# A change to a kernel

A Trainium2 kernel in Tile for eight cores. Each change is traced through the code before it is run; then its result is given, and at the end why.

## The inputs

From the reference program:

~~~python
kernel_name = 'mk_conv_preact_d1_conv_nchw384_a99822'
~~~

The reference program's inputs, by name, type and shape, before any split over the cores:

~~~text
x: bfloat16 [128, 384, 14, 14]
L0_conv_qw: bfloat16 [256, 384]
L0_conv_qb: bfloat16 [256]
L0_conv_q_s: bfloat16 [256]
L0_conv_q_t: bfloat16 [256]
L0_conv_kw: bfloat16 [256, 384]
L0_conv_kb: bfloat16 [256]
L0_conv_k_s: bfloat16 [256]
L0_conv_k_t: bfloat16 [256]
L0_conv_vw: bfloat16 [1024, 384]
L0_conv_vb: bfloat16 [1024]
L0_conv_v_s: bfloat16 [1024]
L0_conv_v_t: bfloat16 [1024]
L0_conv_lvw: bfloat16 [1024, 3, 3]
L0_conv_lvb: bfloat16 [1024]
L0_conv_lv_s: bfloat16 [1024]
L0_conv_lv_t: bfloat16 [1024]
L0_conv_th1w: bfloat16 [8, 8]
L0_conv_th1b: bfloat16 [8]
L0_conv_th2w: bfloat16 [8, 8]
L0_conv_th2b: bfloat16 [8]
L0_conv_ab: bfloat16 [8, 196]
L0_conv_pw: bfloat16 [384, 1024]
L0_conv_pb: bfloat16 [384]
L0_conv_p_s: bfloat16 [384]
L0_conv_p_t: bfloat16 [384]
~~~

## The kernel

This version passes the check below. Parts that the changes do not touch are left out, as marked.

~~~python
from concourse import mybir
import concourse.bass as bass
from concourse.masks import make_identity
from concourse.libnrt import PhysicalAddress
from concourse.replica_groups import get_dma_mask_from_physical
dt = mybir.dt
ACT = mybir.ActivationFunctionType
ALU = mybir.AluOpType
AX = mybir.AxisListType
GROUPS = [list(range(8))]
SCALE = 32 ** -0.5
NB = 16
NPAIR = NB // 2
# ... lines 14 to 18 left out
        pa = PhysicalAddress.from_rid_pnc(arm.pa.rid, pnc, arm.node_id_4)
        if pa.to_logical() == want:
            return pa
    raise ValueError("rank not on the chip")
def kernel(tc, ins, outs):
    nc = tc.nc
    bf, f32 = dt.bfloat16, dt.float32
    PE, DVE, SC, PL = nc.tensor, nc.vector, nc.scalar, nc.gpsimd
    P = {k.replace("L0_conv_", ""): v for k, v in ins.items()}
    out = outs[0]
    from contextlib import ExitStack
    with ExitStack() as es:
        cp = es.enter_context(tc.sbuf_pool(name="const", bufs=1))
        wk = es.enter_context(tc.sbuf_pool(name="work", bufs=2))
        pmm = es.enter_context(tc.psum_pool(name="pmm", bufs=8))
        plg = po = pmm
# ... lines 35 to 41 stand in the diff
        wp = tp_.tile([128, 3, 1024], bf, name="wp")
        vecs = {}
        ET = mybir.EngineType
        es.enter_context(tc.manual_schedule(engines={ET.PE, ET.DVE, ET.Activation, ET.Pool}))
        msd = tc.manual_schedule(engines={ET.SP})
        msd.__enter__()
        def vload(eng, nm, n):
            t = tp_.tile([128, n], bf, name="v_" + nm)
            eng.dma_start(out=t[:], in_=P[nm].rearrange("(m p) -> p m", p=128))
            vecs[nm] = t
        def vloads(eng, nms, n):
            for nm in nms:
                vload(eng, nm, n)
        th1T = tp_.tile([8, 8], bf, name="th1T")
        th2T = tp_.tile([8, 8], bf, name="th2T")
        th1r = tp_.tile([1, 8], bf, name="th1r")
        abt = tp_.tile([8, 14, 14], bf, name="abt")
        kron = cp.tile([113, 112], bf, name="kron")
# ... lines 60 to 86 stand in the diff
                nc.sync.dma_start(
                    out=vec2[8 * i + 4 * q:8 * i + 4 * q + 4, :, :],
                    in_=P[nm].rearrange("(q T r c) -> q r T c", q=2, T=4, r=4)[q])
        for p in range(3, NPAIR):
            nc.sync.dma_start(out=xtile[p][:], in_=xv[:, 2 * p:2 * p + 2, :])
        identf = cp.tile([128, 128], f32, name="identf")
        make_identity(nc, identf[:])
        onesg = cp.tile([128, 128], f32, name="onesg")
        PL.memset(onesg[:], 0.25)
        og = onesg[:].rearrange("p (a b) -> p a b", b=4)
        PL.affine_select(out=og, in_=og, compare_op=ALU.is_ge, fill=0.0, base=0,
                         pattern=[[-4, 32], [0, 4]], channel_multiplier=1)
        PL.affine_select(out=og, in_=og, compare_op=ALU.is_ge, fill=0.0, base=3,
                         pattern=[[4, 32], [0, 4]], channel_multiplier=-1)
# ... lines 101 to 127 stand in the diff
        wqkT = cp.tile([128, 3, 512], bf, name="wqkT")
        wvT = cp.tile([128, 3, 1024], bf, name="wvT")
        def wtrans(dst, src_m, m, eng, rhs=None):
            tp = mm_tile([128, 3, 128], bf if rhs is None else f32)
            s3 = src_m[:, m, :].rearrange("p (c t) -> p t c", t=3)
            for t in range(3):
                if rhs is None:
                    PE.transpose(tp[:, t, :], s3[:, t, :], ident[:])
                else:
                    PE.matmul(tp[:, t, :], s3[:, t, :], rhs, start=True, stop=True)
            return lambda: eng(dst[:, :, 128 * m:128 * m + 128], tp[:])
        def stats_a(p):
            st = wk.tile([128, 2, 2, 6], f32, name="st")
            ag = wk.tile([128, 2, 2], f32, name="ag")
            for s in range(2):
                for h in range(2):
                    DVE.bn_stats(st[:, s, h, :], xtile[p][:, s, 294 * h:294 * h + 294])
            for s in range(2):
                DVE.bn_aggr(ag[:, s, :], st[:, s, :, :].rearrange("p a b -> p (a b)"))
            sq = wk.tile([128, 2], f32, name="sq")
            DVE.tensor_tensor(sq[:], ag[:, :, 0], ag[:, :, 0], ALU.mult)
            DVE.tensor_tensor(ag[:, :, 1], ag[:, :, 1], sq[:], ALU.add)
            return ag
        def stats_m(ag):
# ... lines 152 to 158 stand in the diff
            DVE.tensor_tensor(ve[:], gs[:, :, 0], gs[:, :, 0], ALU.mult)
# ... lines 160 to 197 stand in the diff
            sc_[nm] = cp.tile([128, 2], f32, name=f"s{nm}")
            be[nm] = cp.tile([128, 2], f32, name=f"b{nm}")
# ... lines 200 to 245 stand in the diff
        wt = tp_.tile([128, 8, 9], f32, name="wt")
        def wd_prep():
            DVE.tensor_tensor(wt[:], lvw[:], vecs["lv_s"][:].unsqueeze(2).broadcast_to([128, 8, 9]), ALU.mult)
            for b in range(4):
                DVE.tensor_copy(i32[32 * b:32 * b + 32, :], identf[32 * b:32 * b + 32, 32 * b:32 * b + 32])
        def wd_mk(T):
            PL.tensor_tensor(Wd[:, T, :, :], wt[:, T, :].unsqueeze(2).broadcast_to([128, 9, 32]),
                             i32[:].unsqueeze(1).broadcast_to([128, 9, 32]), ALU.mult)
        def lb_prep():
            vp2 = mm_tile([128, 24], bf)
            PE.transpose(vp2[:], vec2[:].rearrange("p a b -> p (a b)"), ident[0:24, 0:24])
            v2T = tp_.tile([128, 24], f32, name="v2T")
            DVE.tensor_copy(v2T[:], vp2[:])
            DVE.tensor_tensor(lbe[:], v2T[:, 0:8], v2T[:, 8:16], ALU.mult)
            DVE.tensor_tensor(lbe[:], lbe[:], v2T[:, 16:24], ALU.add)
        pbe = cp.tile([128, 3], f32, name="pbe")
        pbf = tp_.tile([128, 3, 3], f32, name="pbf")
        pwT = cp.tile([128, 8, 3, 128], bf, name="pwT")
        wpp = tp_.tile([128, 3, 8, 128], bf, name="wpp")
        def pw_prep():
            DVE.tensor_copy(pbf[:], pbv[:])
            DVE.tensor_tensor(pbe[:], pbf[:, 0, :], pbf[:, 1, :], ALU.mult)
            DVE.tensor_tensor(pbe[:], pbe[:], pbf[:, 2, :], ALU.add)
        def pw_scale(t, q):
            PL.tensor_scalar(wpp[:, t, 4 * q:4 * q + 4, :].rearrange("p r (T c) -> p r T c", c=32),
                             wp[:, t, 512 * q:512 * q + 512].rearrange("p (T r c) -> p r T c", r=4, c=32),
                             pbf[:, 1, t:t + 1], 1.0, ALU.mult, ALU.mult)
        def pw_block(k):
            tp = mm_tile([128, 3, 128], bf)
            for t in range(3):
                PE.transpose(tp[:, t, :], wpp[:, t, k, :], ident[:])
            return lambda: (SC.copy if k % 2 else DVE.tensor_copy)(pwT[:, k, :, :], tp[:])
        st_ = {}
        light = []
        def a_units(p):
            vpd = Vp[p % 2]
            d = st_.setdefault(p, {})
            d["vp"] = vpd
            def proj(w, m):
                ps = mm_tile([128, 2, 196])
                for t in range(3):
                    PE.matmul(ps[:], w[:, t, 128 * m:128 * m + 128], d["xn"][:, :, 196 * t:196 * t + 196],
                              start=(t == 0), stop=(t == 2))
                return ps
            def qk(m):
                if m == 0:
                    d["q"] = e1.tile([128, 2, 2, 196], bf, name="q_sb")
                    d["k"] = wk.tile([128, 2, 2, 196], bf, name="k_sb")
                    d["Qs"] = wk.tile([128, 2, 28, 8, 14], bf, name="Qs")
# ... lines 295 to 315 stand in the diff
                return lambda: SC.activation(vpd[:, m, :, 1:15, 1:15], ps[:].rearrange("p s (a b) -> p s a b", b=14), ACT.Identity,
                                             bias=be["v"][:, m:m + 1])
            def vt(j):
                if j == 0:
                    d["VT"] = wk.tile([112, 2, 2, 8, 128], bf, name="VT")
                s, jb = j // 2, j % 2
# ... lines 322 to 328 stand in the diff
            return U, V, W
        def b_qk(p, n):
            d = st_[p]
            s, i2 = n // 7, n % 7
            if n == 0:
                d["A2T"] = wk.tile([112, 2, 14, 2, 112], bf, name="A2T")
            if i2 == 0:
                d["nmx", s] = wk.tile([112, 14], f32, name="nmx")
                d["rsm", s] = wk.tile([112, 14], f32, name="rsm")
                d["kS", s] = wk.tile([113, 14, 112], bf, name="kS")
            lg = plg.tile([112, 2, 196], f32, name="lg", tag="mm")
            z = wk.tile([112, 2, 196], f32, name="z")
            Pt, nmx, rsm = Pb[(2 * p + s) % NPB], d["nmx", s], d["rsm", s]
            for u in range(2):
                iy = 2 * i2 + u
                for kt in range(2):
                    PE.matmul(lg[:, u, :], d["Qs"][:, kt, 14 * s + iy, :, :].rearrange("p a b -> p (a b)"), d["k"][:, kt, s, :],
                              start=(kt == 0), stop=(kt == 1))
            return lambda: b_soft(p, n, lg, z, Pt, nmx, rsm)
        def b_soft(p, n, lg, z, Pt, nmx, rsm):
            i2 = n % 7
            for u in range(2):
                iy = 2 * i2 + u
                DVE.tensor_tensor_reduce(z[:, u, :], lg[:, u, :],
                                         D2[:, 13 - iy:27 - iy, :].rearrange("p a b -> p (a b)"),
                                         1.0, 3.0e38, ALU.add, ALU.min, nmx[:, iy:iy + 1])
            for u in range(2):
                iy = 2 * i2 + u
                SC.activation(Pt[0:112, iy, :, 1:15], z[:, u, :].rearrange("p (a b) -> p a b", b=14), ACT.Exp,
                              bias=nmx[:, iy:iy + 1], scale=-1.0, accum_out=rsm[:, iy:iy + 1])
        def b_norm(p, n):
            d = st_[p]
            s, i2 = n // 7, n % 7
            rvt = rv[(2 * p + s) % NPB]
            DVE.reciprocal(rvt[0:112, 2 * i2:2 * i2 + 2], d["rsm", s][:, 2 * i2:2 * i2 + 2])
            for u in range(2):
                iy = 2 * i2 + u
                PL.tensor_scalar(d["kS", s][:, iy, :], kron[:], rvt[:, iy:iy + 1], 1.0, ALU.mult, ALU.mult)
        def b_mix(p, n):
            d = st_[p]
            s, i2 = n // 7, n % 7
            Pt = Pb[(2 * p + s) % NPB]
            mx = mm_tile([112, 2, 2, 112])
            for u in range(2):
                iy = 2 * i2 + u
# ... lines 374 to 389 stand in the diff
                            PE.matmul(ob[r][32 * T:32 * T + 32, :, :].rearrange("p s (a b) -> p s a b", b=14),
# ... lines 391 to 399 stand in the diff
                                PE.matmul(ob[r][32 * T:32 * T + 32, s, :].rearrange("p (a b) -> p a b", b=14),
                                          VT[:, s, jb, 4 * q + T, 32 * r:32 * r + 32],
# ... lines 402 to 408 stand in the diff
                        else:
                            DVE.tensor_scalar(o_sb[:, k, :, :], ob[r][:], lbe[:, k:k + 1], 0.0, ALU.add, ALU.max)
                return ev
            def pj(t):
                if t == 0:
                    d["y"] = evt[p % 2][:, 0, :, :]
                    open_gather(p, 1)
                y = d["y"]
                ps = mm_tile([128, 2, 196])
                for k in range(8):
                    PE.matmul(ps[:], pwT[:, k, t, :], d["o"][:, k, :, :], start=(k == 0), stop=(k == 7))
                def ev():
                    DVE.scalar_tensor_tensor(y[:, :, 196 * t:196 * t + 196], ps[:], pbe[:, t:t + 1],
                                             xtile[p][:, :, 196 * t:196 * t + 196], ALU.add, ALU.add)
# ... lines 423 to 438 stand in the diff
                            PE.matmul(ob[r][32 * T:32 * T + 32, :, :].rearrange("p s (a b) -> p s a b", b=14),
                                      Wd[32 * r:32 * r + 32, 4 * q + T, t, :],
                                      vpd[32 * r:32 * r + 32, 4 * q + T, :, dy:dy + 14, dx:dx + 14],
                                      start=(t == 0), stop=(t == 8), tile_position=(32 * r, 32 * T), skip_group_check=True)
# ... lines 443 to 450 stand in the diff
            def av(q):
                if q == 0:
                    e["o"] = e1.tile([128, 8, 196], bf, name="o_s")
                ob = [po.tile([128, 196], f32, name=f"os{r}", tag="mm") for r in range(4)]
                for r in range(4):
                    PE.matmul(ob[r][:], ident[:], d["cs"][:, 4 * q + r, s, :], start=True, stop=False, skip_group_check=True)
                for r in range(4):
                    for jb in range(2):
                        for T in range(4):
                            PE.matmul(ob[r][32 * T:32 * T + 32, :].rearrange("p (a b) -> p a b", b=14),
                                      d["VT"][:, s, jb, 4 * q + T, 32 * r:32 * r + 32],
                                      d["A2T"][:, s, :, jb, 14 * (4 * q + T):14 * (4 * q + T) + 14],
                                      start=False, stop=(jb == 1), tile_position=(0, 32 * T), skip_group_check=True)
                for r in range(4):
                    k = 4 * q + r
                    if r % 2 == 0:
                        SC.activation(e["o"][:, k, :], ob[r][:], ACT.Relu, bias=lbe[:, k:k + 1])
                    else:
                        DVE.tensor_scalar(e["o"][:, k, :], ob[r][:], lbe[:, k:k + 1], 0.0, ALU.add, ALU.max)
            def pj(t):
                if "y" not in d:
                    d["y"] = evt[p % 2][:, 0, :, :]
                    open_gather(p, 3)
                ps = mm_tile([128, 196])
                for k in range(8):
                    PE.matmul(ps[:], pwT[:, k, t, :], e["o"][:, k, :], start=(k == 0), stop=(k == 7))
                DVE.scalar_tensor_tensor(d["y"][:, s, 196 * t:196 * t + 196], ps[:], pbe[:, t:t + 1],
                                         xtile[p][:, s, 196 * t:196 * t + 196], ALU.add, ALU.add)
            return [F(1200, av, q) for q in range(2)], [F(800, pj, t) for t in range(3)]
# ... lines 480 to 484 left out
        def send(p, parts):
            ev, cc = evt[p % 2], col["cc"]
            flat = ev[:].rearrange("p r s f -> p r (s f)")
            for arm in tc.SwitchCoreId([ET.Pool, ET.SP], n=256):
                root, r = chip_core(arm, 0), arm.logical % 8
                if r:
                    for i, (lo, hi) in enumerate(parts):
                        cc.remote_dma(flat[:, r, lo:hi], flat[:, 0, lo:hi], remote_sem=cc.sems[i], pid=root.pnc,
                                      routing_id=root.rid, dma_engine_mask=get_dma_mask_from_physical(arm.pa.phys, root.phys))
                    continue
                cc.wait_entry_barrier(synchronizes=[])
                inc = sum(get_dma_mask_from_physical(chip_core(arm, k).phys, root.phys).bit_count() for k in range(1, 8))
                for i, (lo, hi) in enumerate(parts):
                    cc.wait_inc(cc.sems[i], inc, acquire=[flat[:, :, lo:hi]])
                for lo, hi in parts:
                    for s in range(2):
                        a, b = max(lo, 588 * s), min(hi, 588 * s + 588)
                        if a < b:
                            nc.sync.dma_start(out=ov[:, :, 2 * p + s, a - 588 * s:b - 588 * s], in_=flat[:, :, a:b])
# ... lines 504 to 526 stand in the diff
                h["ag"] = stats_a(p)
# ... lines 528 to 535 stand in the diff
            nslots = 14 if p < NPAIR else 5
            units = []
            plan = None
            if p == 0:
# ... lines 540 to 579 stand in the diff
            def flush(keep=0):
                while len(pend) > keep:
                    pend.pop(0)()
            def emit(u):
                e_ = u[1]()
                flush()
                if e_:
                    pend.append(e_)
            for n in range(nslots):
                es_ = []
                if G < ntot:
                    es_.append(b_qk(G // 14, G % 14))
                if 1 <= G <= ntot:
                    b_norm((G - 1) // 14, (G - 1) % 14)
                flush()
                if 3 <= G < ntot + 3:
# ... lines 596 to 602 stand in the diff
                if plan is not None:
                    for u in plan[n]:
                        emit(u)
                else:
                    while ui < len(units) and done + units[ui][0] / 2 <= total * (n + 1) / nslots:
                        emit(units[ui])
                        done += units[ui][0]
                        ui += 1
            while ui < len(units):
                emit(units[ui])
                ui += 1
            flush()
            while light:
                light.pop(0)()
            if p == 0:
# ... lines 618 to 620 left out
                evt = [el.tile([128, 8, 2, 588], bf, name=f"ev{i}") for i in range(2)]
        send(NPAIR - 1, [(0, 588), (588, 980), (980, 1176)])
~~~

## The check

Each version is built for the chip and then run in the instruction-level simulator with its race detector on. The run must end, and the outputs must be finite and agree with the reference within bounds. A version can fail by a data race, a semaphore race, a deadlock, NaN or inf, wrong values, a read of memory that it has not written, or a refusal by the build. The simulator fills memory that was never written with NaN and refuses most reads of bytes that still belong to an earlier tile. Tile gives a tile its slot at its first write; tiles of one tag take their slots in the order in which the code first writes them, while other ready work may be reordered; a deadlock over slots is found when the kernel is built.

## Change 1, to the kernel above

~~~diff
--- before.py
+++ after.py
@@ -35,7 +35,11 @@
         e1 = es.enter_context(tc.sbuf_pool(name="e1", bufs=1))
         es2 = ExitStack()
         tp_ = es2.enter_context(tc.sbuf_pool(name="setup", bufs=1))
+        o196 = tp_.tile([1, 196], bf, name="o196")
+        DVE.memset(o196[:], 1.0)
         xv = P["x"].rearrange("s (p t) h w -> p s (t h w)", t=3)
+        NPB = 2
+        Pb = [cp.tile([113, 14, 14, 16], bf, name=f"Pb{i}") for i in range(NPB)]
         xtile = [cp.tile([128, 2, 588], bf, name=f"x{p}") for p in range(NPAIR)]
         wq = tp_.tile([128, 4, 384], bf, name="wq")
         wv = tp_.tile([128, 8, 384], bf, name="wv")
@@ -60,27 +64,30 @@
         lvw = tp_.tile([128, 8, 9], bf, name="lvw")
         pbv = tp_.tile([128, 3, 3], bf, name="pbv")
         vec2 = tp_.tile([24, 4, 32], bf, name="vec2")
+        nc.gpsimd.dma_start(out=th1T[:], in_=P["th1w"].rearrange("g h -> h g"))
+        nc.gpsimd.dma_start(out=abt[:], in_=P["ab"].rearrange("h (y x) -> h y x", x=14))
+        nc.gpsimd.dma_start(out=th1r[:], in_=P["th1b"].rearrange("(o g) -> o g", o=1))
         nc.sync.dma_start(out=xtile[0][:, 0, :], in_=xv[:, 0, :])
         nc.scalar.dma_start(out=xtile[0][:, 1, :], in_=xv[:, 1, :])
+        vloads(nc.scalar, ("k_s", "kb", "k_t"), 2)
+        vload(nc.scalar, "v_s", 8)
         nc.sync.dma_start(out=wq[:, 0:2, :], in_=P["qw"].rearrange("(m p) c -> p m c", p=128))
-        nc.sync.dma_start(out=th1T[:], in_=P["th1w"].rearrange("g h -> h g"))
         vloads(nc.sync, ("q_s", "qb", "q_t"), 2)
         nc.sync.dma_start(out=wq[:, 2:4, :], in_=P["kw"].rearrange("(m p) c -> p m c", p=128))
-        nc.sync.dma_start(out=abt[:], in_=P["ab"].rearrange("h (y x) -> h y x", x=14))
-        nc.sync.dma_start(out=th1r[:], in_=P["th1b"].rearrange("(o g) -> o g", o=1))
-        vloads(nc.sync, ("k_s", "kb", "k_t"), 2)
         nc.sync.dma_start(out=wv[:], in_=P["vw"].rearrange("(m p) c -> p m c", p=128))
-        vloads(nc.sync, ("v_s",), 8)
         nc.sync.dma_start(out=th2T[:], in_=P["th2w"].rearrange("g h -> h g"))
         nc.sync.dma_start(out=kron[112:113, :].rearrange("p (g i) -> p g i", i=14),
                           in_=P["th2b"].rearrange("(o g i) -> o g i", o=1, i=1).broadcast_to([1, 8, 14]))
         vloads(nc.sync, ("vb", "v_t"), 8)
+        for i in range(NPB):
+            nc.sync.dma_start(out=Pb[i][112:113, :, :, 1:15].rearrange("p a b c -> p (a b) c"),
+                              in_=o196[:, 0:14].unsqueeze(1).broadcast_to([1, 196, 14]))
         nc.sync.dma_start(out=xtile[1][:], in_=xv[:, 2:4, :])
+        for i, nm in enumerate(("pb", "p_s", "p_t")):
+            nc.sync.dma_start(out=pbv[:, i, :], in_=P[nm].rearrange("(p t) -> p t", t=3))
+        nc.sync.dma_start(out=wp[:], in_=P["pw"].rearrange("(p t) c -> p t c", t=3))
         nc.sync.dma_start(out=lvw[:], in_=P["lvw"].rearrange("(m p) a b -> p m (a b)", p=128))
         vload(nc.sync, "lv_s", 8)
-        nc.sync.dma_start(out=wp[:], in_=P["pw"].rearrange("(p t) c -> p t c", t=3))
-        for i, nm in enumerate(("pb", "p_s", "p_t")):
-            nc.sync.dma_start(out=pbv[:, i, :], in_=P[nm].rearrange("(p t) -> p t", t=3))
         nc.sync.dma_start(out=xtile[2][:], in_=xv[:, 4:6, :])
         for i, nm in enumerate(("lvb", "lv_s", "lv_t")):
             for q in range(2):
@@ -101,27 +108,18 @@
         mhalf = cp.tile([128, 2], f32, name="mhalf")
         PL.memset(mhalf[:], -0.5)
         Vp = [cp.tile([128, 8, 2, 16, 16], bf, name=f"Vp{i}") for i in range(2)]
-        NPB = 2
-        Pb = [cp.tile([113, 14, 14, 16], bf, name=f"Pb{i}") for i in range(NPB)]
         rv = [cp.tile([113, 14], f32, name=f"rv{i}") for i in range(NPB)]
         ident = cp.tile([128, 128], bf, name="ident")
-        one = cp.tile([128, 1], f32, name="one")
-        DVE.memset(one[:], 1.0)
-        def ones_row(i):
-            SC.activation(Pb[i][96:113, :, :, 1:15].rearrange("p a b c -> p (a b) c"),
-                          one[96:113, :].unsqueeze(2).broadcast_to([17, 196, 14]), ACT.Copy)
         def pads(i, eng):
             eng.memset(Pb[i][:, :, :, 0:16:15], 0.0)
         def vpads(i, eng):
             eng.memset(Vp[i][:, :, :, 0:16:15, :], 0.0)
             eng.memset(Vp[i][:, :, :, 1:15, 0:16:15], 0.0)
-        ones_row(0)
         L14 = tp_.tile([8, 14, 8, 14], bf, name="L14")
         DVE.memset(L14[:], 0.0)
-        o196 = tp_.tile([1, 196], bf, name="o196")
-        DVE.memset(o196[:], 1.0)
         for i in range(NPB):
             DVE.memset(rv[i][96:113, :], 1.0)
+        vpads(0, DVE)
         DVE.tensor_copy(ident[:], identf[:])
         def mm_tile(shape, d=f32, name="mm"):
             return pmm.tile(shape, d, name=name, tag="mm")
@@ -152,7 +150,7 @@
             gp = mm_tile([128, 4])
             PE.matmul(gp[:], onesg[:], ag[:].rearrange("p a b -> p (a b)"), start=True, stop=True)
             return gp
-        def stats_b(p, gp, eng, m3=None):
+        def stats_b(gp):
             gs = wk.tile([128, 2, 2], f32, name="gs")
             DVE.tensor_copy(gs[:].rearrange("p a b -> p (a b)"), gp[:])
             ve = wk.tile([128, 2], f32, name="ve")
@@ -160,38 +158,21 @@
             DVE.scalar_tensor_tensor(ve[:], gs[:, :, 1], 1e-5, ve[:], ALU.add, ALU.subtract)
             rs = wk.tile([128, 2], f32, name="grs")
             PL.tensor_tensor(rs[:], ve[:], mhalf[:], ALU.pow)
-            if m3:
-                for kt in range(2):
-                    DVE.tensor_scalar(th1s[:, kt, :], m3[kt][:], -SCALE, None, ALU.mult)
+            return gs, rs
+        def stats_x(p, gs, rs):
             nm = wk.tile([128, 2], f32, name="gnm")
             DVE.scalar_tensor_tensor(nm[:], gs[:, :, 0], -1.0, rs[:], ALU.mult, ALU.mult)
             xn = wk.tile([128, 2, 588], bf, name="xn")
             for s in range(2):
-                eng.tensor_scalar(xn[:, s, :], xtile[p][:, s, :], rs[:, s:s + 1], nm[:, s:s + 1],
-                                  ALU.mult, ALU.add)
+                DVE.tensor_scalar(xn[:, s, :], xtile[p][:, s, :], rs[:, s:s + 1], nm[:, s:s + 1], ALU.mult, ALU.add)
             return xn
-        def stats(p):
-            return stats_b(p, stats_a(p), PL)
         ind14 = tp_.tile([8, 8, 14], bf, name="ind14")
         ind32 = tp_.tile([8, 8, 32], bf, name="ind32")
         sel14 = tp_.tile([14, 8, 14], bf, name="sel14")
-        DVE.tensor_copy(ind32[:], ident[0:8, 0:8].unsqueeze(2).broadcast_to([8, 8, 32]))
-        DVE.tensor_copy(ind14[:], ident[0:8, 0:8].unsqueeze(2).broadcast_to([8, 8, 14]))
-        DVE.tensor_copy(sel14[:], ident[0:14, 0:14].unsqueeze(1).broadcast_to([14, 8, 14]))
-        vpads(0, DVE)
-        gp0 = stats_m(stats_a(0))
+        absym = tp_.tile([8, 14, 27], bf, name="absym")
+        thb = tp_.tile([1, 8, 14], bf, name="thb")
         th1s = cp.tile([128, 2, 8], f32, name="th1s")
-        m3 = []
-        for kt in range(2):
-            t_ = mm_tile([128, 8])
-            PE.matmul(t_[:], ind32[:, 4 * kt:4 * kt + 4, :].rearrange("p a b -> p (a b)"), th1T[:], start=True, stop=True)
-            m3.append(t_)
-        for m in (0, 1):
-            wtrans(wqkT, wq, m, SC.copy)()
-        xn0 = stats_b(0, gp0, DVE, m3)
-        for m in (2, 3):
-            wtrans(wqkT, wq, m, SC.copy)()
-        ones_row(1)
+        D2 = cp.tile([112, 27, 14], f32, name="D2")
         sc_ = {}
         be = {}
         def qk_vec(nm):
@@ -200,46 +181,46 @@
             DVE.tensor_copy(sc_[nm][:], vecs[nm + "_s"][:])
             DVE.tensor_tensor(be[nm][:], vecs[nm + "b"][:], vecs[nm + "_s"][:], ALU.mult)
             DVE.tensor_tensor(be[nm][:], be[nm][:], vecs[nm + "_t"][:], ALU.add)
-        qk_vec("q")
-        D2 = cp.tile([112, 27, 14], f32, name="D2")
-        def bias_table():
-            absym = tp_.tile([8, 14, 27], bf, name="absym")
-            DVE.tensor_copy(absym[:, :, 13:27], abt[:])
-            DVE.tensor_copy(absym[:, :, 0:13], abt[:, :, 13:0:-1])
+        def bias_pre():
             la = L14[:]
             diag = bass.AP(tensor=la.tensor, offset=la.offset, ap=[list(la.ap[0]), [113, 14], [14, 8]])
-            DVE.tensor_copy(diag, th1T[:].unsqueeze(1).broadcast_to([8, 14, 8]))
-            thb = tp_.tile([1, 8, 14], bf, name="thb")
-            DVE.tensor_copy(thb[:], th1r[:].unsqueeze(2).broadcast_to([1, 8, 14]))
-            T1 = mm_tile([112, 14, 14])
-            PE.matmul(T1[:], thb[:].rearrange("p a b -> p (a b)"), o196[:], start=True, stop=False)
-            for x0 in range(14):
+            PL.tensor_copy(diag, th1T[:].unsqueeze(1).broadcast_to([8, 14, 8]))
+            PL.tensor_copy(absym[:, :, 13:27], abt[:])
+            PL.tensor_copy(absym[:, :, 0:13], abt[:, :, 13:0:-1])
+            PL.tensor_copy(thb[:], th1r[:].unsqueeze(2).broadcast_to([1, 8, 14]))
+        def bias_mm(T1, lo, hi):
+            if lo == 0:
+                PE.matmul(T1[:], thb[:].rearrange("p a b -> p (a b)"), o196[:], start=True, stop=False)
+            for x0 in range(lo, hi):
                 PE.matmul(T1[:], L14[:, x0, :, :].rearrange("p a b -> p (a b)"), absym[:, :, 13 - x0:27 - x0],
                           start=False, stop=(x0 == 13))
+        def bias_ev(T1):
             DVE.tensor_scalar(D2[:, 13:27, :], T1[:], -1.0, None, ALU.mult)
             DVE.tensor_copy(D2[:, 0:13, :], D2[:, 26:13:-1, :])
-        def kron_table():
-            th2r = tp_.tile([8, 8, 14], bf, name="th2r")
-            DVE.tensor_copy(th2r[:], th2T[:].unsqueeze(2).broadcast_to([8, 8, 14]))
+        th2r = tp_.tile([8, 8, 14], bf, name="th2r")
+        def kron_pre():
+            PL.tensor_copy(ind14[:], ident[0:8, 0:8].unsqueeze(2).broadcast_to([8, 8, 14]))
+            PL.tensor_copy(sel14[:], ident[0:14, 0:14].unsqueeze(1).broadcast_to([14, 8, 14]))
+            PL.tensor_copy(th2r[:], th2T[:].unsqueeze(2).broadcast_to([8, 8, 14]))
+        def kron_mm():
             s14 = sel14[:].rearrange("p a b -> p (a b)")
-            k1 = mm_tile([112, 112])
-            PE.matmul(k1[:], s14, s14, start=True, stop=True)
-            k2 = mm_tile([112, 112])
-            PE.matmul(k2[:], ind14[:].rearrange("p a b -> p (a b)"), th2r[:].rearrange("p a b -> p (a b)"), start=True, stop=True)
+            k12 = mm_tile([112, 2, 112])
+            PE.matmul(k12[:, 0, :], s14, s14, start=True, stop=True)
+            PE.matmul(k12[:, 1, :], ind14[:].rearrange("p a b -> p (a b)"), th2r[:].rearrange("p a b -> p (a b)"), start=True, stop=True)
+            return k12
+        def kron_ev(k12):
             dmask = tp_.tile([112, 112], f32, name="dmask")
-            SC.copy(dmask[:], k1[:])
-            DVE.tensor_tensor(kron[0:112, :], k2[:], dmask[:], ALU.mult)
+            SC.copy(dmask[:], k12[:, 0, :])
+            DVE.tensor_tensor(kron[0:112, :], k12[:, 1, :], dmask[:], ALU.mult)
         def v_prep():
-            sc_["v"] = cp.tile([128, 8], f32, name="sv")
             be["v"] = cp.tile([128, 8], f32, name="bv")
-            DVE.tensor_copy(sc_["v"][:], vecs["v_s"][:])
             DVE.tensor_tensor(be["v"][:], vecs["vb"][:], vecs["v_s"][:], ALU.mult)
             DVE.tensor_tensor(be["v"][:], be["v"][:], vecs["v_t"][:], ALU.add)
         dg = tp_.tile([128, 8, 128], bf, name="dg")
         def v_diag(m):
-            DVE.tensor_scalar(dg[:, m, :], ident[:], sc_["v"][:, m:m + 1], 1.0, ALU.mult, ALU.mult)
+            SC.activation(dg[:, m, :], ident[:], ACT.Copy, scale=sc_["v"][:, m:m + 1])
         def v_w(m):
-            return wtrans(wvT, wv, m, SC.copy if m % 2 else DVE.tensor_copy, dg[:, m, :])
+            return wtrans(wvT, wv, m, SC.copy if m % 2 or m < 3 else DVE.tensor_copy, dg[:, m, :])
         Wd = cp.tile([128, 8, 9, 32], bf, name="Wd")
         lbe = cp.tile([128, 8], f32, name="lbe")
         i32 = tp_.tile([128, 32], f32, name="i32")
@@ -295,21 +276,25 @@
                 kt = m % 2
                 ps = proj(wqkT, m)
                 def ev():
-                    if m < 2:
+                    if m == 1 and p == 0:
+                        SC.activation(d["q"][:, kt, :, :], ps[:], ACT.Identity, bias=be["q"][:, kt:kt + 1], scale=sc_["q"][:, kt:kt + 1])
+                    elif m < 2:
                         DVE.tensor_scalar(d["q"][:, kt, :, :], ps[:], sc_["q"][:, kt:kt + 1], be["q"][:, kt:kt + 1], ALU.mult, ALU.add)
-                        def qs(g):
-                            (PL if g % 2 else DVE).tensor_scalar(
-                                d["Qs"][:, kt, :, g, :], d["q"][:, kt, :, :].rearrange("p s (a b) -> p (s a) b", b=14),
-                                th1s[:, kt, g:g + 1], 1.0, ALU.mult, ALU.mult)
-                        for g in range(8):
-                            if p == 0:
-                                qs(g)
-                            else:
-                                light.append(lambda g=g: qs(g))
                     elif p == 0:
                         SC.activation(d["k"][:, kt, :, :], ps[:], ACT.Identity, bias=be["k"][:, kt:kt + 1], scale=sc_["k"][:, kt:kt + 1])
                     else:
                         DVE.tensor_scalar(d["k"][:, kt, :, :], ps[:], sc_["k"][:, kt:kt + 1], be["k"][:, kt:kt + 1], ALU.mult, ALU.add)
+                    if m < 2:
+                        def qs(g, eng, lo=0, hi=2):
+                            eng.tensor_scalar(
+                                d["Qs"][:, kt, 14 * lo:14 * hi, g, :], d["q"][:, kt, lo:hi, :].rearrange("p s (a b) -> p (s a) b", b=14),
+                                th1s[:, kt, g:g + 1], 1.0, ALU.mult, ALU.mult)
+                        for g in range(8):
+                            if p == 0:
+                                qs(g, PL if g % 3 == 2 else DVE, 0, 1)
+                                light.append(lambda g=g: qs(g, PL if g % 2 else DVE, 1, 2))
+                            else:
+                                light.append(lambda g=g: qs(g, PL if g % 2 else DVE))
                 return ev
             def v(m):
                 ps = proj(wvT, m)
@@ -322,7 +307,7 @@
                 tp = mm_tile([112, 8, 128], bf)
                 for T in range(8):
                     PE.transpose(tp[:, T, :], vpd[:, T, s, 1 + 7 * jb:8 + 7 * jb, :].rearrange("p a b -> p (a b)"), ident[:])
-                return lambda: DVE.tensor_copy(d["VT"][:, s, jb, :, :], tp[:])
+                return lambda: (SC.copy if j % 2 else DVE.tensor_copy)(d["VT"][:, s, jb, :, :], tp[:])
             U = [(600, lambda m=m: qk(m)) for m in (0, 2, 1, 3)]
             V = [(600, lambda m=m: v(m)) for m in range(8)]
             W = [(530, lambda j=j: vt(j)) for j in range(4)]
@@ -374,16 +359,18 @@
                 for jb in range(2):
                     PE.matmul(mx[:, u, jb, :], Pt[:, iy, 7 * jb:7 * jb + 7, :].rearrange("p a b -> p (a b)"), d["kS", s][:, iy, :],
                               start=True, stop=True)
-            eng = DVE.tensor_copy if n % 5 == 0 else SC.copy
+            eng = DVE.tensor_copy if n % 4 == 1 else SC.copy
             return lambda: eng(d["A2T"][:, s, 2 * i2:2 * i2 + 2, :, :], mx[:])
         def c_units(p):
             d = st_[p]
             vpd = d["vp"]
-            def cv(q):
-                if q == 0:
+            def cv(q, part):
+                if q == 0 and part == 0:
                     d["o"] = e1.tile([128, 8, 2, 196], bf, name="o_sb")
-                d["ob"] = ob = [po.tile([128, 2, 196], f32, name=f"ob{r}", tag="mm") for r in range(4)]
-                for t in range(9):
+                if part == 0:
+                    d["ob"] = [po.tile([128, 2, 196], f32, name=f"ob{r}", tag="mm") for r in range(4)]
+                ob = d["ob"]
+                for t in range(3 * part, 3 * part + 3):
                     dy, dx = t // 3, t % 3
                     for r in range(4):
                         for T in range(4):
@@ -391,9 +378,9 @@
                                       Wd[32 * r:32 * r + 32, 4 * q + T, t, :],
                                       vpd[32 * r:32 * r + 32, 4 * q + T, :, dy:dy + 14, dx:dx + 14],
                                       start=(t == 0), stop=False, tile_position=(32 * r, 32 * T), skip_group_check=True)
-            def av(q):
+            def av(q, h):
                 ob, o_sb, VT, A2T = d["ob"], d["o"], d["VT"], d["A2T"]
-                for r in range(4):
+                for r in (2 * h, 2 * h + 1):
                     for s in range(2):
                         for jb in range(2):
                             for T in range(4):
@@ -402,7 +389,7 @@
                                           A2T[:, s, :, jb, 14 * (4 * q + T):14 * (4 * q + T) + 14],
                                           start=False, stop=(s == 1 and jb == 1), tile_position=(0, 32 * T), skip_group_check=True)
                 def ev():
-                    for r in range(4):
+                    for r in (2 * h, 2 * h + 1):
                         k = 4 * q + r
                         if r % 2 == 0:
                             SC.activation(o_sb[:, k, :, :], ob[r][:], ACT.Relu, bias=lbe[:, k:k + 1])
@@ -423,16 +410,18 @@
                     if t == 2:
                         send(p, [(0, 1176)])
                 return ev
-            return [(1810, lambda: cv(0)), (1620, lambda: av(0))], [(1810, lambda: cv(1)), (1620, lambda: av(1))], \
-                [(1600, lambda t=t: pj(t)) for t in range(3)]
+            return [F(0, cv, 0, i) for i in range(3)] + [F(0, av, 0, h) for h in range(2)], \
+                [F(0, cv, 1, i) for i in range(3)] + [F(0, av, 1, h) for h in range(2)], [(1600, lambda t=t: pj(t)) for t in range(3)]
         def conv_units(p):
             d = st_[p]
             vpd = d["vp"]
-            def cv(q):
-                if q == 0:
+            def cv(q, part):
+                if q == 0 and part == 0:
                     d["cs"] = el.tile([128, 8, 2, 196], bf, name="cs")
-                ob = [po.tile([128, 2, 196], f32, name=f"ob{r}", tag="mm") for r in range(4)]
-                for t in range(9):
+                if part == 0:
+                    d["ob"] = [po.tile([128, 2, 196], f32, name=f"ob{r}", tag="mm") for r in range(4)]
+                ob = d["ob"]
+                for t in range(3 * part, 3 * part + 3):
                     dy, dx = t // 3, t % 3
                     for r in range(4):
                         for T in range(4):
@@ -443,8 +432,8 @@
                 def ev():
                     for r in range(4):
                         (SC.copy if r % 2 == 0 else DVE.tensor_copy)(d["cs"][:, 4 * q + r, :, :], ob[r][:])
-                return ev
-            return [F(1810, cv, 0), F(1810, cv, 1)]
+                return ev if part == 2 else None
+            return [F(0, cv, q, i) for q in range(2) for i in range(3)]
         def cs_units(p, s):
             d = st_[p]
             e = {}
@@ -504,23 +493,52 @@
             col["cm"].__exit__(None, None, None)
         def F(t, f, *a):
             return (t, lambda: f(*a))
-        st_[0] = {"xn": xn0}
+        st_[0] = {}
         AU = {}
         AU[0] = U, V, W = a_units(0)
-        e_ = U[0][1]()
+        DVE.tensor_copy(ind32[:], ident[0:8, 0:8].unsqueeze(2).broadcast_to([8, 8, 32]))
+        bias_pre()
+        ag0 = stats_a(0)
+        for m in range(2):
+            wtrans(wqkT, wq, m, SC.copy)()
+        gp0 = stats_m(ag0)
+        gr0 = stats_b(gp0)
+        sc_["v"] = cp.tile([128, 8], f32, name="sv")
+        SC.copy(sc_["v"][:], vecs["v_s"][:])
+        m3 = []
+        for kt in range(2):
+            t_ = mm_tile([128, 8])
+            PE.matmul(t_[:], ind32[:, 4 * kt:4 * kt + 4, :].rearrange("p a b -> p (a b)"), th1T[:], start=True, stop=True)
+            m3.append(t_)
+        for kt in range(2):
+            DVE.tensor_scalar(th1s[:, kt, :], m3[kt][:], -SCALE, None, ALU.mult)
+        for m in range(2, 4):
+            wtrans(wqkT, wq, m, SC.copy)()
+        T1 = mm_tile([112, 14, 14])
+        bias_mm(T1, 0, 14)
+        kron_pre()
+        st_[0]["xn"] = stats_x(0, *gr0)
+        qk_vec("q")
         qk_vec("k")
-        e_()
-        e_ = U[1][1]()
-        e_()
-        U[2][1]()()
-        U[3][1]()()
-        bias_table()
-        pads(0, DVE)
-        kron_table()
-        pads(1, PL)
+        for m in range(4):
+            v_diag(m)
+        evs = [U[i][1]() for i in (0, 2)]
+        evs[0]()
+        bias_ev(T1)
+        evs[1]()
+        for i in (1, 3):
+            U[i][1]()()
+        k12 = kron_mm()
+        kron_ev(k12)
         v_prep()
-        v_diag(0)
-        v_diag(1)
+        for m in range(4, 8):
+            v_diag(m)
+        pend0 = []
+        for m in range(3):
+            pend0.append(v_w(m))
+            if m:
+                pend0.pop(0)()
+        pend0.pop(0)()
         def stats_units(p):
             h = {}
             def a_():
@@ -528,8 +546,10 @@
             def m_():
                 h["gp"] = stats_m(h["ag"])
             def b_():
-                st_.setdefault(p, {})["xn"] = stats_b(p, h["gp"], DVE)
-            return [F(0, a_), F(100, m_), F(0, b_)]
+                h["b"] = stats_b(h["gp"])
+            def x_():
+                st_.setdefault(p, {})["xn"] = stats_x(p, *h["b"])
+            return [F(0, a_), F(100, m_), F(0, b_), F(0, x_)]
         G = 0
         ntot = 14 * NPAIR
         for p in range(NPAIR + 1):
@@ -540,40 +560,38 @@
                 S1 = stats_units(1)
                 AU[1] = a_units(1)
                 U1 = AU[1][0]
-                pool = [F(10, wd_prep)] + [F(10, wd_mk, T) for T in range(4)] + [F(10, pw_prep)]
-                pool += [F(10, pw_scale, t, 0) for t in range(3)] + [F(10, wd_mk, T) for T in range(4, 8)]
-                pool += [F(10, pw_scale, t, 1) for t in range(3)]
-                for m in range(8):
-                    if m < 6:
-                        units += [F(10, v_diag, m + 2)]
-                    units += [F(250, v_w, m)]
-                    if m >= 1:
-                        units += [V[m - 1]]
-                    units += [pool.pop(0)]
-                    if m in (2, 4, 5):
-                        units += [S1[(2, 4, 5).index(m)]]
-                units += [V[7], pool.pop(0), U1[0], pool.pop(0), U1[1], W[0], pool.pop(0), U1[2], W[1],
-                          pool.pop(0), U1[3], W[2], pool.pop(0), W[3], F(10, vpads, 1, PL)] + pool
-                for k in range(8):
-                    units += [F(250, pw_block, k)]
-                units += [F(10, lb_prep)]
+                S2 = stats_units(2)
+                vw = [F(250, v_w, m) for m in range(8)]
+                pwb = [F(250, pw_block, k) for k in range(8)]
+                pws = [F(10, pw_scale, t, q) for q in range(2) for t in range(3)]
+                wdm = [F(10, wd_mk, T) for T in range(8)]
+                plan = [[vw[3], V[0], vw[4], V[1], F(10, pads, 0, PL), F(10, pw_prep), S1[0]],
+                        [vw[5], V[2], vw[6], V[3], F(10, wd_prep)] + pws[:1],
+                        [vw[7], V[4], S1[1], V[5], S1[2], F(10, pads, 1, DVE)] + pws[1:2],
+                        [V[6], S1[3], V[7]] + pws[2:4], [U1[0], W[0], U1[1]], [U1[2], W[1], U1[3]] + pws[4:], [W[2], wdm[0], wdm[1]],
+                        [W[3], pwb[0], S2[0], wdm[2]], [pwb[1], pwb[2], wdm[3], F(10, vpads, 1, DVE)], [pwb[3], S2[1], F(10, lb_prep), wdm[4]],
+                        [pwb[4], S2[2], wdm[5]], [pwb[5], S2[3], wdm[6]], [pwb[6], wdm[7]], [pwb[7]]]
+                carry = []
             elif p < NPAIR:
                 c0, c1, c2 = c_units(p - 1)
                 _, V, W = AU[p]
                 if p + 1 < NPAIR:
-                    S = stats_units(p + 1)
+                    S = stats_units(p + 2) if p + 2 < NPAIR else [F(0, lambda: None)] * 4
                     AU[p + 1] = a_units(p + 1)
                     U = AU[p + 1][0]
-                    plan = [[S[0], c0[0]], [V[0], V[1]], [V[2], V[3]], [S[1], c0[1]], [S[2], V[4], V[5], V[6]], [c1[0]],
-                            [V[7], U[0]], [U[1], U[2]], [c1[1]], [U[3], W[0]], [c2[0]], [c2[1]], [c2[2], W[1]], [W[2], W[3]]]
+                    plan = [[c0[0], V[0]] + carry[:1], [c0[1], V[1]] + carry[1:], [c0[2], V[2], V[3]], [c0[3], V[4]], [c0[4], U[0]],
+                            [c1[0], V[5]], [c1[1], U[2], V[6]], [c1[2], V[7], S[0]], [c1[3], W[0], S[1]], [c1[4], W[1], S[2]],
+                            [U[1], S[3], U[3]], [c2[0]], [c2[1]], [c2[2]]]
+                    carry = W[2:]
                 else:
                     cl = conv_units(p)
                     a0, p0 = cs_units(p, 0)
                     a1, p1 = cs_units(p, 1)
-                    plan = [[c0[0]], [V[0], V[1]], [V[2], V[3]], [c0[1]], [V[4], V[5], V[6]], [c1[0]], [V[7]], [W[0], W[1]],
-                            [c1[1]], [cl[0]], [c2[0], W[2]], [c2[1], W[3]], [cl[1]], [c2[2]]]
+                    plan = [[c0[0], V[0]] + carry[:1], [c0[1], V[1]] + carry[1:], [c0[2], V[2], V[3]], [c0[3], c0[4]],
+                            [c1[0], V[4], V[5]], [c1[1], V[6], V[7]], [c1[2], W[0], W[1]], [c1[3], c1[4]], [cl[0], W[2]], [cl[1], W[3]],
+                            [cl[2], c2[0]], [cl[3], cl[4]], [cl[5], c2[1]], [c2[2]]]
             else:
-                plan = [a0, p0[:2], p0[2:], a1, p1]
+                plan = [a0[:1], a0[1:] + p0[:1], p0[1:], a1, p1]
             total = sum(t for t, _ in units)
             done, ui = 0, 0
             pend = []
@@ -596,7 +614,7 @@
                     es_.append(b_mix((G - 3) // 14, (G - 3) % 14))
                 for f in es_:
                     f()
-                for _ in range(2):
+                for _ in range(4 if p == 0 else 2):
                     if light:
                         light.pop(0)()
                 G += 1
~~~

### Trace

1. The hunks, in order.
   - Top: `o196` memset and `Pb` tiles move up.
   - Loads: `th1T`, `abt`, `th1r` go to `nc.gpsimd`; k and `v_s` vectors go to `nc.scalar`; two DMAs fill `Pb[i][112:113, :, :, 1:15]`; `wp` and `pbv` load sooner.
   - `one` and `ones_row` are removed; `vpads(0, DVE)` moves up.
   - `stats_b` is split into `stats_b` and `stats_x`; the old eager setup is removed.
   - `bias_table` becomes pre, mm and ev; `kron_table` likewise, with one bank `k12`; `v_diag` moves to ScalarE.
   - `qk` eviction: for pair 0, half of `Qs` is deferred to `light`.
   - `vt` and `b_mix` change eviction engine.
   - `cv` splits into three parts and `av` into two halves, in `c_units`; `cv` also in `conv_units`.
   - New setup sequence and new plans; stats run two pairs ahead; `carry` delays W[2:]; `light` pops four per slot at p = 0.

2. `Pb` row 112. Who writes it before `b_mix` reads 113 partitions? The DMA writes columns 1 to 14: out is [1, 196, 14] with steps 16 and 1, in is `o196[:, 0:14]` with a step of 0 over 196. A repeated source is legal, and each destination element is named once. `pads(i, ...)` writes columns 0 and 15 on all 113 partitions. `pads(0, PL)` is emitted in slot 0 and `pads(1, DVE)` in slot 2. The first `b_mix` on `Pb[0]` is at G = 3, and on `Pb[1]` at G = 10. Exp fills partitions 0:112. Every byte read has a writer traced earlier, so Tile orders them. `o196` is written by the DVE memset, traced before the DMA.

3. Removed names. Is `one`, `stats` or `m3=` still used? The printed remainder uses `stats_units`, and `m3` is local to the new setup. `sc_["v"]` is now made before `v_diag` and filled by `SC.copy`. `be["v"]` is made by `v_prep` before V[0]. `kron`'s row 112 keeps its DMA, and `rv[i][96:113]` keeps its memset to 1.0.

4. Bias table. Pool writes `L14`'s diagonal after `DVE.memset(L14[:], 0.0)`, which is traced earlier, and fills `absym` and `thb`; all of these lie in SBUF, so GpSimd may touch them. `bias_mm(T1, 0, 14)` starts with the K = 1 matmul, start=True, then runs x0 = 0..13, with stop at 13. `bias_ev` comes later on DVE. Nothing else writes T1's bank while it is live.

5. `k12` is [112, 2, 112] fp32, 896 bytes, one bank. Two start=True matmuls share it. The Trainium skill's PSUM page says `first_mm` clears bits and not data, and neither half accumulates further, so half 0 survives. `SC.copy` reads half 0 and DVE reads half 1 after `dmask`; that dependency orders the two same-bank reads.

6. Setup order for deadlock under manual order. PSUM tiles: two wtrans, gp0, two m3, two wtrans, T1 make eight; U[0] is the ninth.
   - ScalarE's copies of wtrans 0 and 1 come before its later work and need only PE, so slots free up.
   - DVE runs `stats_a`, the `gs` copy, the `th1s` scales, then `stats_x`, which waits for Pool's pow. Pool's pow follows `bias_pre`, which needs DMAs and the `L14` memset.
   - T1 is freed by `bias_ev`, emitted after `evs[0]`, whose matmuls precede it. No cycle appears.

7. `v_diag`: ScalarE Copy with `scale=sc_["v"][:, m:m + 1]`, an fp32 [128, 1] operand. The Trainium skill's ScalarE page allows per-partition pointer scales and plain copies on this engine. For m < 4 it is emitted before `v_w(0..2)`; the rest come before `vw[4]`. `vw[3]` in slot 0 has its diagonal.

8. Pair 0's `Qs`. qk(0) and qk(1) write rows 0:14 at once and queue 16 lambdas for rows 14:28. Four pops per slot end them in slot 3. `b_qk` for s = 1 begins at n = 7. `q_sb` has one buffer: pair 1's first write is U1[0]'s eviction in slot 4, after all 16 reads were emitted. Pair 1's own 16 pop later, or in the closing `while light`.

9. The p = 0 plan counts 7 + 3 + 4 = 14 lists. `wvT` 0..2 come from `pend0`; vw[3..7] land in slots 0 to 2; V[7] is in slot 3. `pws` is cut 1, 1, 2, 2, ending in slot 5 before pwb[0] in slot 7. `pw_prep` is in slot 0, `wd_prep` in slot 1, wdm from slot 6 to 12; `Wd` is first read at p = 1. W[0] in slot 4 follows V[7]'s eviction, flushed by the next emit. Setup tiles have no printed use after p = 0.

10. xn has two buffers with stats two ahead. xn2 (S2[3], slot 11) takes xn0's place, last read by V[7] in slot 3. At p = 1, xn3 (S[3], slot 10) takes xn1's, last read by V[7] in slot 7; U of pair 2 reads xn2. At p = 6 the four `lambda: None` units return None. At p = 7 no U runs. `gs` and `grs` now live across a slot, but only one stats unit is open at a time.

11. `carry`. W[2] and W[3] of pair p run in slots 0 and 1 of p + 1; `carry` is consumed before being reassigned. `av` starts in slot 3, and `b_mix` for n = 13 falls at slot 2. V of p + 1 writes the other `Vp`. VT of p + 1 (slot 9) takes pair p - 1's place, whose `av` ended an iteration before. In iteration p = 7, carry serves pair 6, and W[2], W[3] of pair 7 sit in slots 8 and 9.

12. Split `cv`/`av`: parts cover taps 0..2, 3..5, 6..8, so start at t = 0 and stop are unchanged. `d["ob"]` is replaced in c1[0], slot 5, after c0[4], whose eviction holds its own `ob` and is flushed by U[0]. In the last plan c0[4] (slot 3) is flushed at slot 4 before c1[0]. Live tiles: four `ob`, one lg, one mx and one or two projections, at most eight, with evictions traced ahead of the reuse. In `conv_units`, part 2 returns the eviction: cl[2]'s is flushed before cl[3]. The last plan also has 14 lists.

13. p = 8: `a0[1:] + p0[:1]` keeps both `av` calls before `pj(0)`; a1 in slot 3 follows the last `b_mix` in slot 2.

14. No fault was found. The riskiest new access is the `Pb` row-112 DMA interleaved with `pads`; both writers are traced before `b_mix`, and Tile orders them. A small remaining doubt is the builder's treatment of Copy with a pointer scale. The forecast is a pass.

Verdict before the run: it passes the check (chance of passing: 80 in 100).

### Result

The version passed the check.

## Why change 1 passed

A near version deadlocked:

~~~text
concourse.bass_interp.DeadlockException: Deadlock detected!
Tile q_sb_587 (needed by I-604, InstTensorScalarPtr from kernel.py::286) is waiting for a slot of tag 'q_sb' (without tag= or offset=, a tile's tag is its name) of pool 'e1' (bufs=1); all of that tag's slots are held by q_sb_321.
Tile lg_655 (needed by I-657, InstMatmult from kernel.py::334) is waiting for a slot of tag 'mm' of pool 'pmm' (bufs=8); all of that tag's slots are held by lg_610, mm_590, mm_595, mm_605, mm_620, mm_633, mm_637, mm_647.
If the tiles on a line above must be live at the same time, raise bufs= for their tag or give some of them another tag.
[cut]
~~~

From that version to this one (the hunks that bear on the fault; 6 others are left out):

~~~diff
--- before.py
+++ after.py
@@ -619,5 +615,5 @@
                 for f in es_:
                     f()
-                for _ in range(3 if p == 0 else 2):
+                for _ in range(4 if p == 0 else 2):
                     if light:
                         light.pop(0)()
~~~

The risky place is `q_sb`, a tag of pool `e1` with `bufs=1`. For pair 0 the change queues 8 + 8 = 16 `qs` lambdas, rows 14 to 27, in `light`, and each reads pair 0's `q_sb`. Pair 1's `q_sb` is first written by the eviction of `U1[0]`, which the plan puts in slot 4. Each slot runs its pops before its plan units.

`range(4 if p == 0 else 2)` empties the queue in slot 3: 4 × 4 = 16. With `range(3 if p == 0 else 2)` slots 0 to 4 pop 5 × 3 = 15. The last lambda, `g = 7` on Pool, is therefore issued in slot 5, behind the eviction that needs the slot its read still holds.

The message agrees: `q_sb_587` waits for `q_sb_321`. The closing of the cycle is likely this: DVE stalls in its fixed order, slot 5's reciprocal stands behind it, Pool's `b_norm` waits for that reciprocal, and the last `qs` stands behind `b_norm`. The full `mm` tag with `lg_655` waiting follows from stalled evictions.

The deciding rule, from the message and the code, is that a one-buffer tag is freed only after all readers of its old tile. The near version gave no program, so nothing of it reached a chip. The earlier kernel issued all pair 0 `qs` at once.

The trace in hindsight. The forecast was right. Step 8 decided it: "Four pops per slot end them in slot 3", 16 reads issued before the slot 4 eviction, is what the near version lacks. It compared the pops with that first write, though it did not note how thin the margin is, 16 against 15 at three per slot.

Step 11 is false in "VT of p + 1 (slot 9)": `W[0]` stands in slot 8 of the steady plan, and in slot 6 of the last one. The conclusion holds, since the older tile's readers were issued an iteration earlier.

Step 12's live bank count was an estimate. The pass settles only that the eight slots give no deadlock when the kernel is built, and with it step 14's doubt over the builder's treatment of Copy with a pointer scale.

To carry over. When work that reads a one-buffer tile is deferred to a queue drained a few items per slot, count the items popped before the slot in which the next tile of that tag is first written.
